# A change to a kernel

A Trainium2 kernel in Tile for eight cores. Each change is traced through the code before it is run; then its result is given, and at the end why.

## The inputs

From the reference program:

~~~python
kernel_name = 'mk_perceiver_d1_seqx_r2_02f293'
~~~

The reference program's inputs, by name, type and shape, before any split over the cores:

~~~text
x: bfloat16 [16, 64, 512]
ctx_768: bfloat16 [16, 512, 384]
L0_xattn_Wq: bfloat16 [512, 512]
L0_xattn_Wk: bfloat16 [384, 512]
L0_xattn_Wv: bfloat16 [384, 512]
L0_xattn_Wo: bfloat16 [512, 512]
L0_xattn_bo: bfloat16 [512]
L0_attn_Wq: bfloat16 [512, 512]
L0_attn_Wk: bfloat16 [512, 512]
L0_attn_Wv: bfloat16 [512, 512]
L0_attn_Wf: bfloat16 [16, 512]
L0_attn_Wg1: bfloat16 [32, 512]
L0_attn_Wg2: bfloat16 [512, 32]
L0_attn_ln_w: bfloat16 [512]
L0_attn_Wo: bfloat16 [512, 512]
L0_ffn_gate_w: bfloat16 [512, 8]
L0_ffn_w1: bfloat16 [8, 512, 2048]
L0_ffn_b1: bfloat16 [8, 2048]
L0_ffn_w2: bfloat16 [8, 2048, 512]
L0_ffn_b2: bfloat16 [8, 512]
~~~

## The kernel

This version passes the check below. Parts that the changes do not touch are left out, as marked.

~~~python
import numpy as np
import ml_dtypes
from concourse import bass, libnrt, mybir
from concourse import replica_groups as RG
from concourse.expressions import smin
BF = mybir.dt.bfloat16
F32 = mybir.dt.float32
I32 = mybir.dt.int32
U32 = mybir.dt.uint32
F16 = mybir.dt.float16
AF = mybir.ActivationFunctionType
OP = mybir.AluOpType
AX = mybir.AxisListType
ET = mybir.EngineType
CORES = ("core_a", "core_b", "hbm")
C0 = 320
PIECES = ((0, 2), (2, 3), (3, 4))
WMAX = 384
YW = 1216
def input_shard_spec():
    return {
        "x": (CORES, None, None),
        "ctx_768": (CORES, None, None),
        "L0_ffn_w1": (CORES, None, None),
        "L0_ffn_w2": (CORES, None, None),
        "L0_ffn_b1": (CORES, None),
        "L0_attn_Wq": (CORES, None),
        "L0_attn_Wk": (CORES, None),
        "L0_attn_Wv": (CORES, None),
        "L0_attn_Wo": (CORES, None),
    }
def _consts():
    idx = np.arange(128)
    ustrict = (idx[:, None] < idx[None, :]).astype(np.float32)
    e64 = np.zeros((128, 64), np.float32)
    e64[idx, idx % 64] = 1.0
    e0 = e64.copy()
    e0[:, 0] = 0.0
    packed = np.concatenate([ustrict, np.ones((128, 128), np.float32), e64, e0], axis=1)
    return packed.astype(ml_dtypes.bfloat16)
def kernel(tc, ins, outs):
    nc = tc.nc
    V, S, G, PE, SY = nc.vector, nc.scalar, nc.gpsimd, nc.tensor, nc.sync
# ... lines 44 to 46 left out
    with ctx:
        cp = ctx.enter_context(tc.sbuf_pool(name="persist", bufs=1))
        wk = ctx.enter_context(tc.sbuf_pool(name="work", bufs=2))
        order = ctx.enter_context(ExitStack())
        abctx = ExitStack()
        ab = abctx.enter_context(tc.sbuf_pool(name="ab", bufs=1))
        pk = _consts()
        cst_d = nc.inline_tensor(pk, name="cst")
        iota_d = nc.inline_tensor(np.tile(np.arange(1, 1025, dtype=np.float16), (128, 1)), name="iotac")
        io8_d = nc.inline_tensor(np.tile(np.arange(8, dtype=np.uint32), (128, 1)), name="iota8")
        cst = cp.tile([128, pk.shape[1]], BF, name="cst")
        idt = cp.tile([128, 128], BF, name="idt")
        id_d = nc.inline_tensor(np.eye(128, dtype=np.float32).astype(ml_dtypes.bfloat16), name="identc")
        ident = idt[:, :]
        ustr = cst[:, 0:128]
        ones = cst[:, 128:256]
        e64 = cst[:, 256:320]
        e0 = cst[:, 320:384]
        iota = cp.tile([128, 1024], F16, name="iota")
        io8 = cp.tile([128, 8], U32, name="io8")
        NG = 1024 + 64
        gwall = ab.tile([128, 8, NG], BF, name="gwall")
        xall = [cp.tile([128, 8, 256], BF, name=f"xall{i}") for i in range(2)]
        mall = cp.tile([128, 8, 16], BF, name="mall")
        PW = [128 * (p[1] - p[0]) for p in PIECES]
        NP = len(PIECES)
        yall = [cp.tile([128, 8, w], BF, name=f"yall{i}") for i, w in enumerate(PW)]
        fall = [cp.tile([128, 8, 256], BF, name=f"fall{i}") for i in range(2)]
        cc = ctx.enter_context(tc.collective(
            replica_groups=[list(range(8))], sems=4 + 2 * NP,
            shared_outs=[gwall[:], mall[:]] + [t[:] for t in xall + yall + fall]))
        ctxn = ab.tile([128, 8, 384], BF, name="ctxn")
        wkt = ab.tile([128, 3, 512], BF, name="wkt")
        wvt = ab.tile([128, 3, 512], BF, name="wvt")
        wqt = ab.tile([128, 4, 512], BF, name="wqt")
        wot = ab.tile([128, 4, 512], BF, name="wot")
        bot = ab.tile([1, 512], BF, name="bot")
        xb = cp.tile([128, 512], BF, name="xb")
        gwn = [ab.tile([128, 512], BF, name=f"gwn{i}") for i in range(2)]
        wfg = ab.tile([48, 512], BF, name="wfg")
        wg2 = ab.tile([128, 4, 32], BF, name="wg2")
        lnb = ab.tile([128, 512], BF, name="lnb")
        gatew = cp.tile([128, 4, 8], BF, name="gatew")
        gater = cp.tile([128, 8], BF, name="gater")
        b1n = cp.tile([16, 128], BF, name="b1n")
        b2n = cp.tile([8, 512], BF, name="b2n")
        w1 = cp.tile([128, 4, 2048], BF, name="w1")
        w2 = cp.tile([128, 16, 512], BF, name="w2")
        yT = cp.tile([128, 4, YW], BF, name="yT")
        hi = slice(64, 128)
        cin = ins["ctx_768"]
        SY.dma_start(out=idt[:], in_=id_d[:, :])
        S.dma_start(out=ctxn[:, 0:4, :], in_=cin[0].rearrange("(p n) d -> p n d", n=4))
        SY.dma_start(out=wkt[:], in_=ins["L0_xattn_Wk"].rearrange("(k p) f -> p k f", p=128))
        S.dma_start(out=ctxn[:, 4:8, :], in_=cin[1].rearrange("(p n) d -> p n d", n=4))
# ... lines 102 to 111 left out
        pid = nc.sync.partition_id()
# ... lines 113 to 122 left out
        nhalf = cp.tile([128, 8], F32, name="nhalf")
        G.memset(nhalf[:], -0.5)
        zer = cp.tile([128, 128], BF, name="zer")
# ... lines 126 to 128 left out
        def rsqrt(o, var, eps, op=OP.add):
            n = var.shape[-1]
            ve = wk.tile([128, 8], F32, name="ve", bufs=4)
            V.tensor_scalar(out=ve[:, 0:n], in0=var, scalar1=eps, scalar2=None, op0=op)
            G.tensor_tensor(out=o, in0=ve[:, 0:n], in1=nhalf[:, 0:n], op=OP.pow)
        def stats(src, eps, nm):
            st = wk.tile([128, 6], F32, name="st" + nm)
            mv = wk.tile([128, 2], F32, name="mv" + nm)
            rs = wk.tile([128, 1], F32, name="rs" + nm)
            V.bn_stats(out=st[:], in_=src)
            V.bn_aggr(out=mv[:], in_=st[:])
            rsqrt(rs[:], mv[:, 1:2], eps)
            return mv, rs
        def tp(dst_ps, src, k):
            PE.transpose(dst_ps, src, ident[0:k, 0:k])
        x2 = cp.tile([128, 512], F32, name="x2")
        x3 = cp.tile([128, 512], F32, name="x3")
        wfgT = ab.tile([128, 4, 48], BF, name="wfgT")
        wg2T = ab.tile([32, 512], BF, name="wg2T")
        b1T = cp.tile([128, 16], F32, name="b1T")
        gwmine = ab.tile([128, NG], BF, name="gwmine")
        gwc = cp.tile([128, 4, 8], F32, name="gwc")
        gch = cp.tile([128, 4, 8], BF, name="gch")
        gcl = cp.tile([128, 4, 8], BF, name="gcl")
# ... lines 153 to 155 left out
        def ptile(shape, dt=F32, name="mm"):
            return ps.tile(shape, dt, name=name, tag="mm", bufs=6)
        def ttile(shape, name="pt", dt=BF):
            return ps.tile(shape, dt, name=name, tag="pt", bufs=2)
        def transpose4(src, ncol=4, c0=0):
            pt = ttile([128, ncol, 128])
            for k in range(ncol):
                tp(pt[:, k, :], src[:, c0 + 128 * k:c0 + 128 * k + 128], 128)
            return pt
        def warm(n):
            wrm = ptile([128, 512])
            for _ in range(n):
                PE.matmul(wrm[:], zer[:, :], zmov, start=True, stop=True)
        ctxT = ab.tile([128, 3, 1024], BF, name="ctxT")
        kT = ab.tile([128, 4, 2, 512], BF, name="kT")
        vv = ab.tile([128, 8, 512], BF, name="vv")
        xn = ab.tile([128, 512], BF, name="xn")
        xnT = ab.tile([128, 4, 128], BF, name="xnT")
        DC, AC = V.tensor_copy, S.copy
        def ctx_t(b, d, ev):
            pt = ttile([128, 4, 128])
            for n in range(4):
                tp(pt[:, n, :], ctxn[:, 4 * b + n, 128 * d:128 * d + 128], 128)
            ev(ctxT[:, d, 512 * b:512 * b + 512], pt[:].rearrange("p a b -> p (a b)"))
        def kmm(pk_, m, b, d):
            PE.matmul(pk_[:], wkt[:, d, 128 * m:128 * m + 128], ctxT[:, d, 512 * b:512 * b + 512], start=d == 0, stop=d == 2)
        def vproj(n, ev):
            pv = ptile([128, 512])
            for d in range(3):
                PE.matmul(pv[:], ctxT[:, d, 128 * n:128 * n + 128], wvt[:, d, :], start=d == 0, stop=d == 2)
            ev(vv[:, n, :], pv[:])
        warm(9)
        G.tensor_tensor(out=gwn[1][hi, :], in0=gwn[1][hi, :], in1=lnb[hi, :], op=OP.mult)
# ... lines 189 to 201 left out
        mv1, rs1 = stats(xb[:], 1e-5, "1")
        def k1(m, ev):
            pk_ = ptile([128, 512])
            for d in range(3):
                kmm(pk_, m, 1, d)
            ev(kT[:, m, 1, :], pk_[:])
        k1(0, AC)
        k1(1, DC)
        V.tensor_scalar(out=xn[:], in0=xb[:], scalar1=mv1[:, 0:1], scalar2=rs1[:], op0=OP.subtract, op1=OP.mult)
# ... lines 211 to 214 left out
        qT = ab.tile([128, 4, 128], BF, name="qT")
# ... lines 216 to 219 left out
        V.tensor_scalar(out=qT[:], in0=pq[:], scalar1=0.125, scalar2=None, op0=OP.mult)
        cm = ab.tile([128, 4], F32, name="cm")
        cmb = ab.tile([128, 4], BF, name="cmb")
        jk = ab.tile([128, 512], BF, name="jk")
# ... lines 224 to 228 left out
        rsum = ab.tile([128, 8], F32, name="rsum")
        rrec = ab.tile([128, 8], F32, name="rrec")
        attnT = ab.tile([128, 8, 4, 128], BF, name="attnT")
        ats = {}
        def score(g):
            sps = [ptile([128, 512]) for _ in range(2)]
            for b0 in range(2):
                for u in range(2):
                    b = b0 ^ u
                    p0 = 64 * u
                    PE.matmul(sps[u][64 * b:64 * b + 64, :], qT[p0:p0 + 64, g, 64 * b:64 * b + 64], kT[p0:p0 + 64, g, b, :], start=True, stop=True)
            for u in range(2):
                h = 2 * g + u
                nm = wk.tile([128, 1], F32, name="nm", bufs=4)
                V.tensor_reduce(out=nm[:], in_=sps[u][:], axis=AX.X, op=OP.max, negate=True)
                at = wk.tile([128, 512], BF, name="at", bufs=4)
                S.activation(out=at[:], in_=sps[u][:], func=AF.Exp, bias=nm[:], scale=1.0, accum_out=rsum[:, h:h + 1])
                ats[h] = at
        def attn_t(h, ev):
            pt = transpose4(ats[h])
            ev(attnT[:, h, :, :], pt[:])
        score(0)
        pgm = ptile([128, 8])
        for k in range(4):
            PE.matmul(pgm[:], ones, gatew[:, k, :], start=k == 0, stop=k == 3)
        gmean = cp.tile([128, 8], F32, name="gmean")
        grc = cp.tile([128, 8], F32, name="grc")
        grh = cp.tile([128, 2, 8], BF, name="grh")
        V.tensor_scalar(out=gmean[:], in0=pgm[:], scalar1=1.0 / 512, scalar2=None, op0=OP.mult)
        G.tensor_tensor(out=grc[hi, :], in0=gater[hi, :], in1=gmean[hi, :], op=OP.subtract)
        G.tensor_copy(grh[hi, 0, :], grc[hi, :])
        G.tensor_tensor(out=grh[hi, 1, :], in0=grc[hi, :], in1=grh[hi, 0, :], op=OP.subtract)
        for i in range(2):
            pt = ptile([128, 4, 128])
            for k in range(4):
                PE.matmul(pt[:, k, :], gwn[i][:, 128 * k:128 * k + 128], ident, start=True, stop=False)
                PE.matmul(pt[:, k, :], cmb[:, i:i + 1].to_broadcast([128, 128]), ident, start=False, stop=True)
            (DC, AC)[i](gwmine[:, 512 * i:512 * i + 512], pt[:].rearrange("p a b -> p (a b)"))
        vproj(2, AC)
        pwg = ptile([128, 4, 8])
        for k in range(4):
            for j in range(2):
                PE.matmul(pwg[:, k, :], gwn[1][hi, 128 * k:128 * k + 128], grh[hi, j, :], start=j == 0, stop=False)
                PE.matmul(pwg[:, k, :], cmb[hi, 1:2].to_broadcast([64, 128]), grh[hi, j, :], start=False, stop=j == 1)
        AC(gwmine[:, 1024:1056], pwg[:].rearrange("p a b -> p (a b)"))
        V.tensor_tensor(out=gwmine[:, 1056:1088], in0=pwg[:].rearrange("p a b -> p (a b)"), in1=gwmine[:, 1024:1056], op=OP.subtract)
        incg = cc.remote_dma_broadcast_einops(gwall[:], gwmine[:], remote_sem=cc.sems[0], repeat="R p f -> S p R f")
        V.tensor_copy(w1[0:1, 0, 0:1], gwmine[0:1, 1087:1088])
        V.tensor_copy(w2[0:1, 0, 0:1], gwmine[0:1, 1087:1088])
        SY.dma_start(out=w1[:], in_=ins["L0_ffn_w1"][0].rearrange("(k p) f -> p k f", p=128))
        SY.dma_start(out=w2[:], in_=ins["L0_ffn_w2"][0].rearrange("(k p) f -> p k f", p=128))
        for i in range(2):
            G.memset(fall[i][:, 1:8, :], 0.0)
        dht = ab.tile([128, 16, 64], BF, name="dht")
        G.tensor_copy(dht[:], e64.unsqueeze(1).to_broadcast([128, 16, 64]))
        G.tensor_tensor(out=gwc[:], in0=gatew[:], in1=gmean[:].unsqueeze(1).to_broadcast([128, 4, 8]), op=OP.subtract)
        G.tensor_copy(gch[:], gwc[:])
        G.tensor_tensor(out=gcl[:], in0=gwc[:], in1=gch[:], op=OP.subtract)
        gv = gwall[:, :, 0:1024].rearrange("p r (a k m o) -> p r a k m o", a=2, k=4, m=2)
        gwg = gwall[:, :, 1024:1088].rearrange("p r (j c) -> p c r j", j=2)
        score(1)
        attn_t(0, DC)
        vproj(3, AC)
        attn_t(1, DC)
        vproj(4, AC)
        score(2)
        attn_t(2, AC)
        vproj(5, DC)
        attn_t(3, DC)
        vproj(6, AC)
        vproj(7, AC)
# ... lines 300 to 308 left out
        po = ptile([128, 8, 64])
        def av(h):
            for n in range(4):
                for b in range(2):
                    PE.matmul(po[64 * b:64 * b + 64, h, :], attnT[:, h, n, 64 * b:64 * b + 64], vv[:, 4 * b + n, 64 * h:64 * h + 64], start=n == 0, stop=n == 3)
        px = ptile([128, 512])
        pxt = ptile([128, 4, 128])
        on = ab.tile([128, 512], BF, name="on")
        oT = ab.tile([128, 4, 128], BF, name="oT")
        def on_half(u):
            c = slice(256 * u, 256 * u + 256)
            V.tensor_tensor(out=on[:, c].rearrange("p (h d) -> p h d", d=64), in0=po[:, 4 * u:4 * u + 4, :], in1=rrec[:, 4 * u:4 * u + 4].unsqueeze(2).to_broadcast([128, 4, 64]), op=OP.mult)
        def ot_half(u):
            pt = transpose4(on, 2, 256 * u)
            DC(oT[:, 2 * u:2 * u + 2, :], pt[:])
        def wo_half(u):
            for k in (2 * u, 2 * u + 1):
                PE.matmul(px[:], oT[:, k, :], wot[:, k, :], start=False, stop=k == 3)
            for m in range(4):
                c = slice(128 * m, 128 * m + 128)
                for k in (2 * u, 2 * u + 1):
                    PE.matmul(pxt[:, m, :], wot[:, k, c], oT[:, k, :], start=False, stop=m == 3 and k == 3)
# ... lines 331 to 342 left out
        junk = wk.tile([1, 1], F32, name="junk")
        S.activation(out=junk[:], in_=rsum[0:1, 7:8], func=AF.Silu)
# ... lines 345 to 357 left out
        x2T = ab.tile([128, 2, 4, 128], BF, name="x2T")
        st2 = wk.tile([128, 6], F32, name="st2")
        mv2 = wk.tile([128, 2], F32, name="mv2")
        rs2 = wk.tile([128, 1], F32, name="rs2")
        AC(x2T[:, 0], pxt[:])
        V.bn_stats(out=st2[:], in_=px[:])
        V.bn_aggr(out=mv2[:], in_=st2[:])
        rsqrt(rs2[:], mv2[:, 1:2], 1e-5)
        V.tensor_tensor(out=x2T[:, 1], in0=pxt[:], in1=x2T[:, 0], op=OP.subtract)
        AC(x2[:], px[:])
        cc.wait_inc(cc.sems[0], incg, acquire=[gwall[:]])
        xT = x2T[:, 0]
        rh2 = ab.tile([128, 1], F32, name="rh2")
        V.tensor_scalar(out=rh2[:], in0=rs2[:], scalar1=0.5, scalar2=None, op0=OP.mult)
        pz = ttile([128, 16], dt=F32)
        for k in range(4):
            PE.matmul(pz[:], xT[:, k, :], wfgT[:, k, 0:16], start=k == 0, stop=k == 3)
        def proj(a, i):
            pp = ptile([128, 8, 64])
            for k in range(4):
                PE.matmul(pp[:], xT[:, k, :], gv[:, :, a, k, i, :], start=k == 0, stop=k == 3)
            return pp[:].rearrange("p r o -> p (r o)")
        pk_, pq_ = proj(0, 1), proj(0, 0)
        sg = ab.tile([128, 16], F32, name="sg")
        sh = ab.tile([128, 16], BF, name="sh")
        sl = ab.tile([128, 16], BF, name="sl")
        kn = ab.tile([128, 512], BF, name="kn")
        qn = ab.tile([128, 512], BF, name="qn")
        S.activation(out=sg[:], in_=pz[:], func=AF.Tanh, scale=rh2[:])
        S.activation(out=kn[:], in_=pk_, func=AF.Silu, scale=rs2[:])
        V.tensor_scalar(out=sg[:], in0=sg[:], scalar1=0.5, scalar2=0.5, op0=OP.mult, op1=OP.add)
        DC(sh[:], sg[:])
        V.tensor_tensor(out=sl[:], in0=sg[:], in1=sh[:], op=OP.subtract)
        S.activation(out=qn[:], in_=pq_, func=AF.Silu, scale=rs2[:])
        pds = [ptile([128, 8, 64]) for _ in range(2)]
        def decay_mm(u):
            for h in range(8 * u, 8 * u + 8):
                for j, s_ in enumerate((sh, sl)):
                    for b in range(2):
                        r = slice(64 * b, 64 * b + 64)
                        PE.matmul(pds[u][r, h % 8, :], s_[r, h:h + 1].to_broadcast([64, 64]), e0[r, :], start=j == 0, stop=j == 1)
        decay_mm(0)
        kgT = ab.tile([128, 4, 128], BF, name="kgT")
        qgT = ab.tile([128, 4, 128], BF, name="qgT")
        k2 = ab.tile([128, 512], BF, name="k2")
        rk = ab.tile([128, 16], F32, name="rk")
# ... lines 404 to 414 left out
        dT = ab.tile([128, 16, 64], BF, name="dT")
        def scan(u):
            V.tensor_tensor_scan(out=dT[:, 8 * u:8 * u + 8, :].rearrange("p h t -> p (h t)"), data0=pds[u][:].rearrange("p h t -> p (h t)"),
                                 data1=dht[:, 8 * u:8 * u + 8, :].rearrange("p h t -> p (h t)"), initial=0.0, op0=OP.mult, op1=OP.add)
        scan(0)
        scan(1)
        an = ab.tile([128, 2, 4, 64], BF, name="an")
        am = ab.tile([128, 16, 64], BF, name="am")
# ... lines 423 to 434 left out
        vg = ab.tile([128, 512], BF, name="vg")
        S.activation(out=vg[:], in_=pv_, func=AF.Silu, scale=rs2[:])
        for j in (2, 3, 0, 1):
            V.tensor_tensor(out=amv[:, j], in0=an[:, j] if j < 2 else pas[j][:], in1=dTv[:, j], op=OP.mult)
        pg = ttile([32, 128], dt=F32)
        for k in range(4):
            PE.matmul(pg[:], wfgT[:, k, 16:48], xT[:, k, :], start=k == 0, stop=k == 3)
        g1T = ab.tile([32, 128], BF, name="g1T")
        AC(g1T[:], pg[:])
        pxl = ptile([128, 8])
        for j, (i, gc) in enumerate(((0, gch), (0, gcl), (1, gch))):
            for k in range(4):
                PE.matmul(pxl[:], x2T[:, i, k, :], gc[:, k, :], start=j == 0 and k == 0, stop=j == 2 and k == 3)
        lx = cp.tile([128, 8], F32, name="lx")
        pgg = ptile([128, 512])
        PE.matmul(pgg[:], g1T[:], wg2T[:], start=True, stop=True)
        tg = ab.tile([128, 512], BF, name="tg")
        S.activation(out=tg[:], in_=pgg[:], func=AF.Tanh, scale=rh2[:])
        AC(lx[:], pxl[:])
        wgs = ab.tile([128, 32], F32, name="wgs")
        wgh = ab.tile([128, 2, 32], BF, name="wgh")
        pt3 = ttile([128, 16])
        tp(pt3[:], b1n[:], 16)
        AC(b1T[:], pt3[:])
        vs = ab.tile([128, 16, 32], BF, name="vs")
        og = ab.tile([128, 512], BF, name="og")
        ogT = ab.tile([128, 4, 128], BF, name="ogT")
        pb = [ptile([128, 8, 32]) for _ in range(2)]
        for u in range(2):
            c = slice(8 * u, 8 * u + 8)
            V.tensor_tensor(out=vs[:, c, :], in0=vg[:, 256 * u:256 * u + 256].rearrange("p (h d) -> p h d", d=32), in1=rk[:, c].unsqueeze(2).to_broadcast([128, 8, 32]), op=OP.mult)
            for h in range(8):
                for b in range(2):
                    r = slice(64 * b, 64 * b + 64)
                    PE.matmul(pb[u][r, h, :], am[r, 8 * u + h, :], vs[r, 8 * u + h, :], start=True, stop=True)
        V.tensor_reduce(out=wgs[:], in_=gwg, axis=AX.XY, op=OP.add)
        for u in range(2):
            c = slice(256 * u, 256 * u + 256)
            V.scalar_tensor_tensor(out=og[:, c], in0=tg[:, c], scalar=1.0, in1=pb[u][:].rearrange("p h d -> p (h d)"), op0=OP.add, op1=OP.mult)
            pt = transpose4(og, 2, 256 * u)
            AC(ogT[:, 2 * u:2 * u + 2, :], pt[:])
        AC(wgh[:, 0, :], wgs[:])
        V.tensor_tensor(out=wgh[:, 1, :], in0=wgs[:], in1=wgh[:, 0, :], op=OP.subtract)
        S.activation(out=junk[:], in_=ogT[0:1, 3, 0:1], func=AF.Gelu)
        mv3, rs3 = stats(og[:], 4e-5, "3")
        pl = ptile([128, 8])
        for j in range(2):
            for k in range(4):
                PE.matmul(pl[:], ogT[:, k, :], wgh[:, j, 8 * k:8 * k + 8], start=j == 0 and k == 0, stop=j == 1 and k == 3)
        py = [ptile([128, 4, 64]) for _ in range(2)]
        for u in range(2):
            for k in range(4):
                PE.matmul(py[u][:], ogT[:, k, :], gv[:, 4 * u:4 * u + 4, 1, k, 1, :], start=k == 0, stop=k == 3)
        lg = cp.tile([128, 8], F32, name="lg")
        m8 = cp.tile([128, 8], F32, name="m8")
        i8 = cp.tile([128, 8], U32, name="i8")
        M12 = cp.tile([128, 2, 8], F32, name="M12")
        msend = cp.tile([128, 8, 16], BF, name="msend")
        V.scalar_tensor_tensor(out=lg[:], in0=pl[:], scalar=rs3[:], in1=lx[:], op0=OP.mult, op1=OP.add)
        V.max(out=m8[:], in_=lg[:])
        V.max_index(out=i8[:], in_max=m8[:], in_values=lg[:])
        V.tensor_tensor(out=M12[:], in0=io8[:].unsqueeze(1).to_broadcast([128, 2, 8]), in1=i8[:, 0:2].unsqueeze(2).to_broadcast([128, 2, 8]), op=OP.is_equal)
        V.tensor_tensor(out=msend[:], in0=M12[:, 0].unsqueeze(2).to_broadcast([128, 8, 16]), in1=M12[:, 1].unsqueeze(2).to_broadcast([128, 8, 16]), op=OP.add)
        inc1 = cc.remote_dma_broadcast_einops(mall[:], msend[:], remote_sem=cc.sems[1], rearrange="R p S f -> S p R f")
        st4 = wk.tile([128, 2, 6], F32, name="st4")
        mv4 = wk.tile([128, 2], F32, name="mv4")
        rs4 = wk.tile([128, 1], F32, name="rs4")
        for u in range(2):
            c = slice(256 * u, 256 * u + 256)
            V.scalar_tensor_tensor(out=x3[:, c], in0=py[u][:].rearrange("p r o -> p (r o)"), scalar=rs3[:], in1=x2[:, c], op0=OP.mult, op1=OP.add)
            V.bn_stats(out=st4[:, u, :], in_=x3[:, c])
        V.bn_aggr(out=mv4[:], in_=st4[:])
        rsqrt(rs4[:], mv4[:, 1:2], 1e-5)
        mine = cp.tile([128, 512], BF, name="mine")
        incx = []
        for i in range(2):
            c = slice(256 * i, 256 * i + 256)
            V.tensor_scalar(out=mine[:, c], in0=x3[:, c], scalar1=mv4[:, 0:1], scalar2=rs4[:], op0=OP.subtract, op1=OP.mult)
            incx.append(cc.remote_dma_broadcast_einops(xall[i][:], mine[:, c], remote_sem=cc.sems[2 + i], repeat="R p f -> S p R f"))
        warm(6)
        cc.wait_inc(cc.sems[1], inc1, acquire=[mall[:]])
        mr = mall[:, :, 0]
        mi = cp.tile([128, 8], BF, name="mi")
        V.tensor_tensor_scan(out=mi[:], data0=ones[:, 0:8], data1=mr, initial=0.0, op0=OP.mult, op1=OP.add)
        plr = ptile([128, 8])
        PE.matmul(plr[:], ustr, mr, start=True, stop=True)
        pof = ptile([128, 8])
        PE.matmul(pof[:], ones, mi[:], start=True, stop=True)
        ofi = cp.tile([1, 8], I32, name="ofi")
        wni = cp.tile([1, 7], I32, name="wni")
        V.tensor_scalar(out=wni[:], in0=pof[0:1, 0:7], scalar1=float(WMAX), scalar2=None, op0=OP.min)
        V.tensor_copy(ofi[:], pof[0:1, :])
        slr = cp.tile([128, 8], F32, name="slr")
        V.scalar_tensor_tensor(out=slr[:], in0=plr[:], scalar=1.0, in1=mr, op0=OP.add, op1=OP.mult)
        P = cp.tile([128, 8, 128], BF, name="P")
        for r in range(8):
            V.tensor_scalar(out=P[:, r, :], in0=iota[:, 0:128], scalar1=slr[:, r:r + 1], scalar2=None, op0=OP.is_equal)
        abctx.close()
        fp = ctx.enter_context(tc.sbuf_pool(name="ffnp", bufs=1))
        why = "counts of a 0/1 mask over 1024 tokens"
        pgx = [ptile([128, 512]) for d in range(4)]
        for d in range(4):
            PE.matmul(pgx[d][:], zer[:, :], zmov, start=True, stop=False)
        _, win = nc.values_load_multi_w_load_instructions(wni[0:1, 0:7], engines=[ET.PE], min_val=0, max_val=WMAX, skip_runtime_bounds_check_because=why, bass_reorder=False)
        cnt = nc.values_load(ofi[0:1, 7:8], min_val=0, max_val=1024, skip_runtime_bounds_check_because=why)
        for i in range(2):
            cc.wait_inc(cc.sems[2 + i], incx[i], acquire=[xall[i][:]])
        with tc.If(cnt > C0):
            mw = fp.tile([128, 8], BF, name="mw")
            sw = fp.tile([128, 8], F32, name="sw")
            Pw = fp.tile([128, 8, 128], BF, name="Pw")
            xw = fp.tile([128, 4, 128], BF, name="xw")
            hw = fp.tile([128, 16, 128], BF, name="hw")
            pg_ = ttile([128, 8], dt=F32)
            V.tensor_tensor(out=mw[:], in0=mi[:], in1=mr, op=OP.subtract)
            PE.matmul(pg_[:], ustr, mr, start=True, stop=False)
            PE.matmul(pg_[:], ones, mw[:], start=False, stop=True)
            V.scalar_tensor_tensor(out=sw[:], in0=pg_[:], scalar=1.0, in1=mr, op0=OP.add, op1=OP.mult)
            V.tensor_scalar(out=sw[:], in0=sw[:], scalar1=-float(C0), scalar2=None, op0=OP.add)
            with tc.For_i(C0, cnt, 128) as c0:
                for r in range(8):
                    V.tensor_scalar(out=Pw[:, r, :], in0=iota[:, 0:128], scalar1=sw[:, r:r + 1], scalar2=None, op0=OP.is_equal)
                V.tensor_scalar(out=sw[:], in0=sw[:], scalar1=-128.0, scalar2=None, op0=OP.add)
                px_ = ttile([128, 4, 128], dt=F32)
                for d in range(4):
                    for r in range(8):
                        PE.matmul(px_[:, d, :], xall[d // 2][:, r, 128 * (d % 2):128 * (d % 2) + 128], Pw[:, r, :], start=r == 0, stop=r == 7)
                V.tensor_copy(xw[:], px_[:])
                for f in range(16):
                    ph = ttile([128, 128], dt=F32)
                    for d in range(4):
                        PE.matmul(ph[:], w1[:, d, 128 * f:128 * f + 128], xw[:, d, :], start=d == 0, stop=d == 3)
                    S.activation(out=hw[:, f, :], in_=ph[:], func=AF.Gelu, bias=b1T[:, f:f + 1], scale=1.0)
                py_ = ttile([128, 4, 128], dt=F32)
                for d in range(4):
                    for f in range(16):
                        PE.matmul(py_[:, d, :], w2[:, f, 128 * d:128 * d + 128], hw[:, f, :], start=f == 0, stop=f == 15)
                V.tensor_copy(yT[:, :, bass.ds(c0, 128)], py_[:])
        xg = fp.tile([128, 4, C0], BF, name="xg")
        hT = fp.tile([128, 16, C0], BF, name="hT")
        ysend = [fp.tile([128, 8, w], BF, name=f"ysend{i}") for i, w in enumerate(PW)]
        pwT = fp.tile([128, 8, 128], BF, name="pwT")
        wT = fp.tile([8, 128], BF, name="wT")
        dlt = cp.tile([128, 1], F32, name="dlt")
        wa = cp.tile([128, 2], F32, name="wa")
        W = cp.tile([128, 8], F32, name="W")
        Wb = cp.tile([128, 8], BF, name="Wb")
        sll = cp.tile([128, 8], F32, name="sll")
        pw = fp.tile([128, 8, 128], BF, name="pw")
        for i in range(2):
            for r in range(8):
                for j in range(2):
                    d = 2 * i + j
                    dst = pgx[d][:, 0:128] if r == 0 else pgx[d][:, bass.ds(win[r - 1], 128)]
                    PE.matmul(dst, xall[i][:, r, 128 * j:128 * j + 128], P[:, r, :], start=False, stop=r == 7)
            for j in range(2):
                (DC, AC)[j](xg[:, 2 * i + j, :], pgx[2 * i + j][:, 0:C0])
        def w1mm(f, ph=None, ds=range(4)):
            ph = ph or ptile([128, C0])
            for d in ds:
                PE.matmul(ph[:], w1[:, d, 128 * f:128 * f + 128], xg[:, d, :], start=d == 0, stop=d == 3)
            if 3 in ds:
                S.activation(out=hT[:, f, :], in_=ph[:], func=AF.Gelu, bias=b1T[:, f:f + 1], scale=1.0)
            return ph
        phs = [w1mm(f, None, (0, 1)) for f in range(2)]
        for f in range(2):
            w1mm(f, phs[f], (2, 3))
        for f in range(2, 4):
            w1mm(f)
        V.scalar_tensor_tensor(out=dlt[:], in0=m8[:, 0:1], scalar=m8[:, 1:2], in1=rs4[:], op0=OP.subtract, op1=OP.mult)
        S.activation(out=dlt[:], in_=dlt[:], func=AF.Tanh, scale=0.5)
        V.tensor_scalar(out=wa[:, 0:1], in0=dlt[:], scalar1=0.5, scalar2=0.5, op0=OP.mult, op1=OP.add)
        V.tensor_scalar(out=wa[:, 1:2], in0=dlt[:], scalar1=-0.5, scalar2=0.5, op0=OP.mult, op1=OP.add)
        V.tensor_scalar(out=M12[:, 0], in0=M12[:, 0], scalar1=wa[:, 0:1], scalar2=None, op0=OP.mult)
        V.scalar_tensor_tensor(out=W[:], in0=M12[:, 1], scalar=wa[:, 1:2], in1=M12[:, 0], op0=OP.mult, op1=OP.add)
# ... lines 610 to 612 left out
        V.scalar_tensor_tensor(out=sll[:], in0=plc[:], scalar=1.0, in1=msend[:, :, 0], op0=OP.add, op1=OP.mult)
# ... lines 614 to 624 left out
        _, offs = nc.values_load_multi_w_load_instructions(ofi[0:1, 0:7], engines=[ET.PE], min_val=0, max_val=1024, skip_runtime_bounds_check_because=why, bass_reorder=False)
        for f in range(12, 16):
            w1mm(f)
        def out_mm(i, fs, pys):
            for f in fs:
                for d in range(*PIECES[i]):
                    PE.matmul(pys[d - PIECES[i][0]][:], w2[:, f, 128 * d:128 * d + 128], hT[:, f, :], start=f == 0, stop=f == 15)
        def y_evict(i, pys):
            lo, up = PIECES[i]
            if up - lo == 1:
                DC(yT[:, lo, 0:C0 // 2], pys[0][:, 0:C0 // 2])
                AC(yT[:, lo, C0 // 2:C0], pys[0][:, C0 // 2:])
            else:
                for d in range(lo, up):
                    (DC, AC)[d % 2](yT[:, d, 0:C0], pys[d - lo][:])
        def send_back(i, between=()):
            lo, up = PIECES[i]
            between = list(between)
            for r0 in range(0, 8, 2):
                if r0 and between:
                    between.pop(0)()
                pt = (ttile if r0 % 4 == 0 else ptile)([128, 2, PW[i]], dt=BF)
                for r in range(r0, r0 + 2):
                    for d in range(lo, up):
                        src = yT[:, d, 0:128] if r == 0 else yT[:, d, bass.ds(offs[r - 1], 128)]
                        PE.transpose(pt[:, r - r0, 128 * (d - lo):128 * (d - lo) + 128], src, ident)
                (DC, AC)[(r0 // 2) % 2](ysend[i][:, r0:r0 + 2, :], pt[:])
            return cc.remote_dma_broadcast_einops(yall[i][:], ysend[i][:], remote_sem=cc.sems[4 + i], rearrange="R p S f -> S p R f")
        def combine(i, inc, es=range(-1, 8), pf=None):
            lo, up = PIECES[i]
            if es[0] < 0:
                cc.wait_inc(cc.sems[4 + i], inc, acquire=[yall[i][:]])
                pf = ptile([128, PW[i]])
            for e in es:
                if e < 0:
                    PE.matmul(pf[:], wT[:], b2n[:, 128 * lo:128 * up], start=True, stop=False)
                else:
                    PE.matmul(pf[:], pwT[:, e, :], yall[i][:, e, :], start=False, stop=e == 7)
            if es[-1] == 7:
                V.tensor_tensor(out=fall[0 if i == 0 else 1][:, 0, 128 * (i == 2):128 * (i == 2) + PW[i]], in0=pf[:], in1=x3[:, 128 * lo:128 * up], op=OP.add)
            return pf
        def deliver():
            part = [(fall[0], slice(0, 256)), (fall[1], slice(0, 128)), (fall[1], slice(128, 256))]
            for arm in tc.SwitchCoreId([ET.Pool, ET.SP], n=128):
                rk_ = arm.logical % 8
                base = arm.logical - rk_
                dst = int(RG.logical_to_physical_core_id(base))
                pa_ = libnrt.PhysicalAddress.from_phys(dst)
                if rk_:
                    for i, (t, c) in enumerate(part):
                        cc.remote_dma(t[:, rk_, c], t[:, 0, c], remote_sem=cc.sems[4 + NP + i], pid=pa_.pnc, routing_id=pa_.rid,
                                      dma_engine_mask=RG.get_dma_mask_from_physical(arm.pa.phys, dst))
                else:
                    tot = sum(bin(RG.get_dma_mask_from_physical(int(RG.logical_to_physical_core_id(base + r)), dst)).count("1") for r in range(1, 8))
                    for i, (t, c) in enumerate(part):
                        cc.wait_inc(cc.sems[4 + NP + i], tot, acquire=[t[:, 1:8, c]])
                        if i != 1:
                            j = min(i, 1)
                            SY.dma_start(out=out[:, 256 * j:256 * j + 256].rearrange("(r p) f -> p r f", p=128), in_=t[:])
        py0 = [ptile([128, C0]) for _ in range(2)]
        out_mm(0, range(16), py0)
        y_evict(0, py0)
        py1 = [ptile([128, C0])]
        py2 = [ptile([128, C0])]
        out_mm(1, range(4), py1)
        inc0 = send_back(0, [lambda f=f: out_mm(1, range(f, f + 2), py1) for f in (4, 6, 8)])
# ... lines 691 to 704 left out
~~~

## The check

Each version is built for the chip and then run in the instruction-level simulator with its race detector on. The run must end, and the outputs must be finite and agree with the reference within bounds. A version can fail by a data race, a semaphore race, a deadlock, NaN or inf, wrong values, a read of memory that it has not written, or a refusal by the build. The simulator fills memory that was never written with NaN and refuses most reads of bytes that still belong to an earlier tile. Tile gives a tile its slot at its first write; tiles of one tag take their slots in the order in which the code first writes them, while other ready work may be reordered; a deadlock over slots is found when the kernel is built.

## Change 1, to the kernel above

~~~diff
--- before.py
+++ after.py
@@ -64,17 +64,18 @@
         e0 = cst[:, 320:384]
         iota = cp.tile([128, 1024], F16, name="iota")
         io8 = cp.tile([128, 8], U32, name="io8")
-        NG = 1024 + 64
+        NG = 1024 + 72
         gwall = ab.tile([128, 8, NG], BF, name="gwall")
-        xall = [cp.tile([128, 8, 256], BF, name=f"xall{i}") for i in range(2)]
+        xall = [cp.tile([128, 8, 128], BF, name=f"xall{i}") for i in range(4)]
+        rall = cp.tile([128, 8, 16], BF, name="rall")
         mall = cp.tile([128, 8, 16], BF, name="mall")
         PW = [128 * (p[1] - p[0]) for p in PIECES]
         NP = len(PIECES)
         yall = [cp.tile([128, 8, w], BF, name=f"yall{i}") for i, w in enumerate(PW)]
         fall = [cp.tile([128, 8, 256], BF, name=f"fall{i}") for i in range(2)]
         cc = ctx.enter_context(tc.collective(
-            replica_groups=[list(range(8))], sems=4 + 2 * NP,
-            shared_outs=[gwall[:], mall[:]] + [t[:] for t in xall + yall + fall]))
+            replica_groups=[list(range(8))], sems=7 + 2 * NP,
+            shared_outs=[gwall[:], mall[:], rall[:]] + [t[:] for t in xall + yall + fall]))
         ctxn = ab.tile([128, 8, 384], BF, name="ctxn")
         wkt = ab.tile([128, 3, 512], BF, name="wkt")
         wvt = ab.tile([128, 3, 512], BF, name="wvt")
@@ -253,11 +254,13 @@
             PE.matmul(pgm[:], ones, gatew[:, k, :], start=k == 0, stop=k == 3)
         gmean = cp.tile([128, 8], F32, name="gmean")
         grc = cp.tile([128, 8], F32, name="grc")
-        grh = cp.tile([128, 2, 8], BF, name="grh")
+        grh = cp.tile([128, 2, 9], BF, name="grh")
         V.tensor_scalar(out=gmean[:], in0=pgm[:], scalar1=1.0 / 512, scalar2=None, op0=OP.mult)
         G.tensor_tensor(out=grc[hi, :], in0=gater[hi, :], in1=gmean[hi, :], op=OP.subtract)
-        G.tensor_copy(grh[hi, 0, :], grc[hi, :])
-        G.tensor_tensor(out=grh[hi, 1, :], in0=grc[hi, :], in1=grh[hi, 0, :], op=OP.subtract)
+        G.memset(grh[hi, 0, 8:9], -1.0 / 512)
+        G.memset(grh[hi, 1, 8:9], 0.0)
+        G.tensor_copy(grh[hi, 0, 0:8], grc[hi, :])
+        G.tensor_tensor(out=grh[hi, 1, 0:8], in0=grc[hi, :], in1=grh[hi, 0, 0:8], op=OP.subtract)
         for i in range(2):
             pt = ptile([128, 4, 128])
             for k in range(4):
@@ -265,16 +268,16 @@
                 PE.matmul(pt[:, k, :], cmb[:, i:i + 1].to_broadcast([128, 128]), ident, start=False, stop=True)
             (DC, AC)[i](gwmine[:, 512 * i:512 * i + 512], pt[:].rearrange("p a b -> p (a b)"))
         vproj(2, AC)
-        pwg = ptile([128, 4, 8])
+        pwg = ptile([128, 4, 9])
         for k in range(4):
             for j in range(2):
                 PE.matmul(pwg[:, k, :], gwn[1][hi, 128 * k:128 * k + 128], grh[hi, j, :], start=j == 0, stop=False)
                 PE.matmul(pwg[:, k, :], cmb[hi, 1:2].to_broadcast([64, 128]), grh[hi, j, :], start=False, stop=j == 1)
-        AC(gwmine[:, 1024:1056], pwg[:].rearrange("p a b -> p (a b)"))
-        V.tensor_tensor(out=gwmine[:, 1056:1088], in0=pwg[:].rearrange("p a b -> p (a b)"), in1=gwmine[:, 1024:1056], op=OP.subtract)
+        AC(gwmine[:, 1024:1060], pwg[:].rearrange("p a b -> p (a b)"))
+        V.tensor_tensor(out=gwmine[:, 1060:1096], in0=pwg[:].rearrange("p a b -> p (a b)"), in1=gwmine[:, 1024:1060], op=OP.subtract)
         incg = cc.remote_dma_broadcast_einops(gwall[:], gwmine[:], remote_sem=cc.sems[0], repeat="R p f -> S p R f")
-        V.tensor_copy(w1[0:1, 0, 0:1], gwmine[0:1, 1087:1088])
-        V.tensor_copy(w2[0:1, 0, 0:1], gwmine[0:1, 1087:1088])
+        V.tensor_copy(w1[0:1, 0, 0:1], gwmine[0:1, 1095:1096])
+        V.tensor_copy(w2[0:1, 0, 0:1], gwmine[0:1, 1095:1096])
         SY.dma_start(out=w1[:], in_=ins["L0_ffn_w1"][0].rearrange("(k p) f -> p k f", p=128))
         SY.dma_start(out=w2[:], in_=ins["L0_ffn_w2"][0].rearrange("(k p) f -> p k f", p=128))
         for i in range(2):
@@ -285,7 +288,7 @@
         G.tensor_copy(gch[:], gwc[:])
         G.tensor_tensor(out=gcl[:], in0=gwc[:], in1=gch[:], op=OP.subtract)
         gv = gwall[:, :, 0:1024].rearrange("p r (a k m o) -> p r a k m o", a=2, k=4, m=2)
-        gwg = gwall[:, :, 1024:1088].rearrange("p r (j c) -> p c r j", j=2)
+        gwg = gwall[:, :, 1024:1096].rearrange("p r (j c) -> p c r j", j=2)
         score(1)
         attn_t(0, DC)
         vproj(3, AC)
@@ -445,14 +448,15 @@
         for j, (i, gc) in enumerate(((0, gch), (0, gcl), (1, gch))):
             for k in range(4):
                 PE.matmul(pxl[:], x2T[:, i, k, :], gc[:, k, :], start=j == 0 and k == 0, stop=j == 2 and k == 3)
-        lx = cp.tile([128, 8], F32, name="lx")
+        lx = cp.tile([128, 9], F32, name="lx")
+        V.tensor_scalar(out=lx[:, 8:9], in0=mv2[:, 0:1], scalar1=-1.0, scalar2=None, op0=OP.mult)
         pgg = ptile([128, 512])
         PE.matmul(pgg[:], g1T[:], wg2T[:], start=True, stop=True)
         tg = ab.tile([128, 512], BF, name="tg")
         S.activation(out=tg[:], in_=pgg[:], func=AF.Tanh, scale=rh2[:])
-        AC(lx[:], pxl[:])
-        wgs = ab.tile([128, 32], F32, name="wgs")
-        wgh = ab.tile([128, 2, 32], BF, name="wgh")
+        AC(lx[:, 0:8], pxl[:])
+        wgs = ab.tile([128, 36], F32, name="wgs")
+        wgh = ab.tile([128, 2, 36], BF, name="wgh")
         pt3 = ttile([128, 16])
         tp(pt3[:], b1n[:], 16)
         AC(b1T[:], pt3[:])
@@ -477,41 +481,49 @@
         V.tensor_tensor(out=wgh[:, 1, :], in0=wgs[:], in1=wgh[:, 0, :], op=OP.subtract)
         S.activation(out=junk[:], in_=ogT[0:1, 3, 0:1], func=AF.Gelu)
         mv3, rs3 = stats(og[:], 4e-5, "3")
-        pl = ptile([128, 8])
+        pl = ptile([128, 9])
         for j in range(2):
             for k in range(4):
-                PE.matmul(pl[:], ogT[:, k, :], wgh[:, j, 8 * k:8 * k + 8], start=j == 0 and k == 0, stop=j == 1 and k == 3)
+                PE.matmul(pl[:], ogT[:, k, :], wgh[:, j, 9 * k:9 * k + 9], start=j == 0 and k == 0, stop=j == 1 and k == 3)
         py = [ptile([128, 4, 64]) for _ in range(2)]
         for u in range(2):
             for k in range(4):
                 PE.matmul(py[u][:], ogT[:, k, :], gv[:, 4 * u:4 * u + 4, 1, k, 1, :], start=k == 0, stop=k == 3)
-        lg = cp.tile([128, 8], F32, name="lg")
+        lg = cp.tile([128, 9], F32, name="lg")
         m8 = cp.tile([128, 8], F32, name="m8")
         i8 = cp.tile([128, 8], U32, name="i8")
         M12 = cp.tile([128, 2, 8], F32, name="M12")
         msend = cp.tile([128, 8, 16], BF, name="msend")
         V.scalar_tensor_tensor(out=lg[:], in0=pl[:], scalar=rs3[:], in1=lx[:], op0=OP.mult, op1=OP.add)
-        V.max(out=m8[:], in_=lg[:])
-        V.max_index(out=i8[:], in_max=m8[:], in_values=lg[:])
+        mine = cp.tile([128, 512], BF, name="mine")
+        st4 = wk.tile([128, 2, 6], F32, name="st4")
+        mv4 = wk.tile([128, 2], F32, name="mv4")
+        rs4 = cp.tile([128, 1], F32, name="rs4")
+        rsend = cp.tile([128, 16], BF, name="rsend")
+        def x3_half(u):
+            c = slice(256 * u, 256 * u + 256)
+            V.scalar_tensor_tensor(out=x3[:, c], in0=py[u][:].rearrange("p r o -> p (r o)"), scalar=rs3[:], in1=x2[:, c], op0=OP.mult, op1=OP.add)
+            S.activation(out=mine[:, c], in_=x3[:, c], func=AF.Identity, bias=lg[:, 8:9], scale=1.0)
+        incx = [0] * 4
+        def gather_x(i):
+            incx[i] = cc.remote_dma_broadcast_einops(xall[i][:], mine[:, 128 * i:128 * i + 128], remote_sem=cc.sems[2 + i], repeat="R p f -> S p R f")
+        V.max(out=m8[:], in_=lg[:, 0:8])
+        x3_half(0)
+        V.max_index(out=i8[:], in_max=m8[:], in_values=lg[:, 0:8])
+        gather_x(0)
         V.tensor_tensor(out=M12[:], in0=io8[:].unsqueeze(1).to_broadcast([128, 2, 8]), in1=i8[:, 0:2].unsqueeze(2).to_broadcast([128, 2, 8]), op=OP.is_equal)
         V.tensor_tensor(out=msend[:], in0=M12[:, 0].unsqueeze(2).to_broadcast([128, 8, 16]), in1=M12[:, 1].unsqueeze(2).to_broadcast([128, 8, 16]), op=OP.add)
         inc1 = cc.remote_dma_broadcast_einops(mall[:], msend[:], remote_sem=cc.sems[1], rearrange="R p S f -> S p R f")
-        st4 = wk.tile([128, 2, 6], F32, name="st4")
-        mv4 = wk.tile([128, 2], F32, name="mv4")
-        rs4 = wk.tile([128, 1], F32, name="rs4")
+        x3_half(1)
+        for i in range(1, 4):
+            gather_x(i)
         for u in range(2):
-            c = slice(256 * u, 256 * u + 256)
-            V.scalar_tensor_tensor(out=x3[:, c], in0=py[u][:].rearrange("p r o -> p (r o)"), scalar=rs3[:], in1=x2[:, c], op0=OP.mult, op1=OP.add)
-            V.bn_stats(out=st4[:, u, :], in_=x3[:, c])
+            V.bn_stats(out=st4[:, u, :], in_=x3[:, 256 * u:256 * u + 256])
         V.bn_aggr(out=mv4[:], in_=st4[:])
         rsqrt(rs4[:], mv4[:, 1:2], 1e-5)
-        mine = cp.tile([128, 512], BF, name="mine")
-        incx = []
-        for i in range(2):
-            c = slice(256 * i, 256 * i + 256)
-            V.tensor_scalar(out=mine[:, c], in0=x3[:, c], scalar1=mv4[:, 0:1], scalar2=rs4[:], op0=OP.subtract, op1=OP.mult)
-            incx.append(cc.remote_dma_broadcast_einops(xall[i][:], mine[:, c], remote_sem=cc.sems[2 + i], repeat="R p f -> S p R f"))
-        warm(6)
+        G.tensor_copy(rsend[:], rs4[:].to_broadcast([128, 16]))
+        incr = cc.remote_dma_broadcast_einops(rall[:], rsend[:], remote_sem=cc.sems[6], repeat="R p f -> S p R f")
+        warm(5)
         cc.wait_inc(cc.sems[1], inc1, acquire=[mall[:]])
         mr = mall[:, :, 0]
         mi = cp.tile([128, 8], BF, name="mi")
@@ -532,20 +544,23 @@
         abctx.close()
         fp = ctx.enter_context(tc.sbuf_pool(name="ffnp", bufs=1))
         why = "counts of a 0/1 mask over 1024 tokens"
-        pgx = [ptile([128, 512]) for d in range(4)]
-        for d in range(4):
+        pgx = [ptile([128, 512]) for d in range(4)] + [ttile([128, 512], dt=F32)]
+        for d in range(5):
             PE.matmul(pgx[d][:], zer[:, :], zmov, start=True, stop=False)
         _, win = nc.values_load_multi_w_load_instructions(wni[0:1, 0:7], engines=[ET.PE], min_val=0, max_val=WMAX, skip_runtime_bounds_check_because=why, bass_reorder=False)
         cnt = nc.values_load(ofi[0:1, 7:8], min_val=0, max_val=1024, skip_runtime_bounds_check_because=why)
-        for i in range(2):
+        for i in range(4):
             cc.wait_inc(cc.sems[2 + i], incx[i], acquire=[xall[i][:]])
+        cc.wait_inc(cc.sems[6], incr, acquire=[rall[:]])
         with tc.If(cnt > C0):
             mw = fp.tile([128, 8], BF, name="mw")
+            rw = fp.tile([128, 8], F32, name="rw")
+            V.tensor_copy(rw[:], rall[:, :, 0])
             sw = fp.tile([128, 8], F32, name="sw")
             Pw = fp.tile([128, 8, 128], BF, name="Pw")
             xw = fp.tile([128, 4, 128], BF, name="xw")
             hw = fp.tile([128, 16, 128], BF, name="hw")
-            pg_ = ttile([128, 8], dt=F32)
+            pg_ = ptile([128, 8])
             V.tensor_tensor(out=mw[:], in0=mi[:], in1=mr, op=OP.subtract)
             PE.matmul(pg_[:], ustr, mr, start=True, stop=False)
             PE.matmul(pg_[:], ones, mw[:], start=False, stop=True)
@@ -553,19 +568,19 @@
             V.tensor_scalar(out=sw[:], in0=sw[:], scalar1=-float(C0), scalar2=None, op0=OP.add)
             with tc.For_i(C0, cnt, 128) as c0:
                 for r in range(8):
-                    V.tensor_scalar(out=Pw[:, r, :], in0=iota[:, 0:128], scalar1=sw[:, r:r + 1], scalar2=None, op0=OP.is_equal)
+                    V.tensor_scalar(out=Pw[:, r, :], in0=iota[:, 0:128], scalar1=sw[:, r:r + 1], scalar2=rw[:, r:r + 1], op0=OP.is_equal, op1=OP.mult)
                 V.tensor_scalar(out=sw[:], in0=sw[:], scalar1=-128.0, scalar2=None, op0=OP.add)
-                px_ = ttile([128, 4, 128], dt=F32)
+                px_ = ptile([128, 4, 128])
                 for d in range(4):
                     for r in range(8):
-                        PE.matmul(px_[:, d, :], xall[d // 2][:, r, 128 * (d % 2):128 * (d % 2) + 128], Pw[:, r, :], start=r == 0, stop=r == 7)
+                        PE.matmul(px_[:, d, :], xall[d][:, r, :], Pw[:, r, :], start=r == 0, stop=r == 7)
                 V.tensor_copy(xw[:], px_[:])
                 for f in range(16):
-                    ph = ttile([128, 128], dt=F32)
+                    ph = ptile([128, 128])
                     for d in range(4):
                         PE.matmul(ph[:], w1[:, d, 128 * f:128 * f + 128], xw[:, d, :], start=d == 0, stop=d == 3)
                     S.activation(out=hw[:, f, :], in_=ph[:], func=AF.Gelu, bias=b1T[:, f:f + 1], scale=1.0)
-                py_ = ttile([128, 4, 128], dt=F32)
+                py_ = ptile([128, 4, 128])
                 for d in range(4):
                     for f in range(16):
                         PE.matmul(py_[:, d, :], w2[:, f, 128 * d:128 * d + 128], hw[:, f, :], start=f == 0, stop=f == 15)
@@ -581,14 +596,22 @@
         Wb = cp.tile([128, 8], BF, name="Wb")
         sll = cp.tile([128, 8], F32, name="sll")
         pw = fp.tile([128, 8, 128], BF, name="pw")
-        for i in range(2):
+        rsb = fp.tile([128, C0], F32, name="rsb")
+        def window(d, r):
+            return pgx[d][:, 0:128] if r == 0 else pgx[d][:, bass.ds(win[r - 1], 128)]
+        def gather_mm(d):
             for r in range(8):
-                for j in range(2):
-                    d = 2 * i + j
-                    dst = pgx[d][:, 0:128] if r == 0 else pgx[d][:, bass.ds(win[r - 1], 128)]
-                    PE.matmul(dst, xall[i][:, r, 128 * j:128 * j + 128], P[:, r, :], start=False, stop=r == 7)
-            for j in range(2):
-                (DC, AC)[j](xg[:, 2 * i + j, :], pgx[2 * i + j][:, 0:C0])
+                PE.matmul(window(d, r), xall[d][:, r, :], P[:, r, :], start=False, stop=r == 7)
+        def gather_evict(d):
+            V.tensor_tensor(out=xg[:, d, :], in0=pgx[d][:, 0:C0], in1=rsb[:], op=OP.mult)
+        for d in range(3):
+            gather_mm(d)
+        for r in range(8):
+            PE.matmul(window(4, r), rall[:, r, 0:1].to_broadcast([128, 128]), P[:, r, :], start=False, stop=r == 7)
+        AC(rsb[:], pgx[4][:, 0:C0])
+        gather_mm(3)
+        for d in range(4):
+            gather_evict(d)
         def w1mm(f, ph=None, ds=range(4)):
             ph = ph or ptile([128, C0])
             for d in ds:
@@ -649,11 +672,11 @@
                         src = yT[:, d, 0:128] if r == 0 else yT[:, d, bass.ds(offs[r - 1], 128)]
                         PE.transpose(pt[:, r - r0, 128 * (d - lo):128 * (d - lo) + 128], src, ident)
                 (DC, AC)[(r0 // 2) % 2](ysend[i][:, r0:r0 + 2, :], pt[:])
-            return cc.remote_dma_broadcast_einops(yall[i][:], ysend[i][:], remote_sem=cc.sems[4 + i], rearrange="R p S f -> S p R f")
+            return cc.remote_dma_broadcast_einops(yall[i][:], ysend[i][:], remote_sem=cc.sems[7 + i], rearrange="R p S f -> S p R f")
         def combine(i, inc, es=range(-1, 8), pf=None):
             lo, up = PIECES[i]
             if es[0] < 0:
-                cc.wait_inc(cc.sems[4 + i], inc, acquire=[yall[i][:]])
+                cc.wait_inc(cc.sems[7 + i], inc, acquire=[yall[i][:]])
                 pf = ptile([128, PW[i]])
             for e in es:
                 if e < 0:
@@ -672,12 +695,12 @@
                 pa_ = libnrt.PhysicalAddress.from_phys(dst)
                 if rk_:
                     for i, (t, c) in enumerate(part):
-                        cc.remote_dma(t[:, rk_, c], t[:, 0, c], remote_sem=cc.sems[4 + NP + i], pid=pa_.pnc, routing_id=pa_.rid,
+                        cc.remote_dma(t[:, rk_, c], t[:, 0, c], remote_sem=cc.sems[7 + NP + i], pid=pa_.pnc, routing_id=pa_.rid,
                                       dma_engine_mask=RG.get_dma_mask_from_physical(arm.pa.phys, dst))
                 else:
                     tot = sum(bin(RG.get_dma_mask_from_physical(int(RG.logical_to_physical_core_id(base + r)), dst)).count("1") for r in range(1, 8))
                     for i, (t, c) in enumerate(part):
-                        cc.wait_inc(cc.sems[4 + NP + i], tot, acquire=[t[:, 1:8, c]])
+                        cc.wait_inc(cc.sems[7 + NP + i], tot, acquire=[t[:, 1:8, c]])
                         if i != 1:
                             j = min(i, 1)
                             SY.dma_start(out=out[:, 256 * j:256 * j + 256].rearrange("(r p) f -> p r f", p=128), in_=t[:])
~~~

### Trace

1. The hunks, in order.
 - Tiles: `NG` goes from 1088 to 1096. `xall` becomes four [128, 8, 128] tiles, `rall` [128, 8, 16] is new, and `sems` becomes 7 + 2·NP.
 - `grh` and `pwg` get a ninth column. `gwmine[:, 1024:1096]` and `gwg` are re-cut.
 - `lx`, `wgs`, `wgh`, `pl` and `lg` grow from 8 to 9 columns per group.
 - `x3_half`, `gather_x` and the `rsend`/`rall` broadcast on `cc.sems[6]` replace the normalise-then-send block. `rs4` moves to `cp`, and `warm(6)` becomes `warm(5)`.
 - `pgx` gains a fifth bank of tag "pt". The `If` body moves from `ttile` to `ptile`, and `rw` is new.
 - The gather becomes per-d, with `rsb` scaling the evicted values.
 - Semaphore bases 4 become 7.

2. Do the widths agree? `pwg` is [128, 4, 9], so flattened it has 36 columns. `gwmine[:, 1024:1060]` takes 36 and `1060:1096` takes 36, which ends exactly at NG = 1024 + 72. The dummy copies read column 1095, the last one. `gwg` splits 72 as (j=2, c=36), and its XY reduction over r and j yields 36, which is `wgs`. `pl` reads `9 * k:9 * k + 9`: k=0 gives 0:9, k=2 gives 18:27, k=3 gives 27:36. All are inside `wgh`.

3. Who writes `grh` column 8? `G.memset(grh[hi, 0, 8:9], -1.0 / 512)` and the 0.0 memset fill both j rows on partitions 64–127. The two other GpSimd instructions fill 0:8. The matmuls read only `grh[hi, j, :]`, so every byte is written. -1/512 is a power of two, exact in bf16. The operands are SBUF, legal for GpSimd.

4. Does column 9 give the mean? For each rank, `pwg[:, k, 8]` is -1/512 times the sum over its 64 output features of `gwn[1] + cmb`. Those are the same weights that `gv[..., 1, k, 1, :]` carries (second half of block k). Summing over eight ranks gives minus the mean over 512. Then `lg[:, 8] = rs3 * pl[:, 8] + lx[:, 8]`, where `lx[:, 8] = -mv2[:, 0]` and `mv2` is `bn_aggr` of `px`, the source of `x2`. Since x3 = rs3·py + x2, `lg[:, 8]` is -mean(x3). The sign and scale are right. `AC(lx[:, 0:8], pxl[:])` writes the other columns, so the 9-wide read of `lx` meets no unwritten byte.

5. The top-two search: `V.max` and `V.max_index` both read `lg[:, 0:8]`, so the mean column cannot win.

6. `x3_half`: VectorE reads one PSUM input, `py[u]`, and SBUF `x2`; ScalarE then writes `mine[:, c]` with a [128, 1] fp32 bias. Half 0 covers columns 0:256, so `gather_x(0)` reads 0:128 after its writer. `gather_x(1)` reads 128:256, also half 0; 2 and 3 come after `x3_half(1)`. The helpers between them use `mine`, `lg` and `x3` after those were created. Nothing later in the printed code rewrites `mine`, so no send reads overwritten bytes.

7. Semaphores: 0 weights, 1 mask, 2–5 x pieces, 6 rs, 7–9 y pieces, 10–12 delivery. With NP=3 that is 13 = 7 + 6. Each index from 0 to 9 has one broadcast stream and one wait. Could a hidden line still use an old base? Lines 691–704 are left out; the printed helpers own every visible `4 + i` and all became `7 + i`. No increment is shared between two waits.

8. Can a wait precede its own core's send? All four `gather_x`, `inc1` and `incr` are written before `cc.wait_inc(cc.sems[1], ...)`. The sends depend on `py`, `lg` and `rs4`, none of which depends on received x, mask or rs data. No cross-core cycle follows.

9. `rall`: is it written before use? `rsend` gets `rs4` broadcast to 16, and `repeat="R p f -> S p R f"` fills all [128, 8, 16] with the form `gwmine` uses. `cc.wait_inc(cc.sems[6], incr, acquire=[rall[:]])` precedes both the `If` and `window(4, r)`. `rall` and `rsend` live in `cp`, so `abctx.close()` does not free them.

10. PSUM slots: "mm" has six and "pt" two, eight banks. `pgx[0..3]` hold four mm slots and `pgx[4]` one pt slot ([128, 512] fp32 = 2048 bytes, one bank). The `If` now needs mm slots with two left. `pg_` takes one and is released by the `sw` instruction. `px_` takes the other, and `xw` releases it. `ph` f=0, f=1, middle f=8 and f=15 alternate on two slots, each released by its Gelu. `py_` follows. At most two are needed at once. `plr` and `pof` are read by `slr`, `wni`, `ofi` before the `If`. Had the old `ttile` stayed, one pt slot would be held; the move avoids that.

11. After the `If`: do `phs` ask for slots while `pgx` lives? `phs` come after all four `gather_evict`, which release the mm slots. `rsb` needs `pgx[4]`, whose eight matmuls follow d=0..2; no evict precedes `AC(rsb...)` in the code, and no matmul in that stretch needs a new slot. Lines 610–612 are left out, including `plc`; any pt tile there comes after `pgx[4]` is released.

12. Windows: `win` is at most 384, so 384 + 128 = 512 fits the bank. The zero matmul with start=True covers `pgx[4]` too (`range(5)`), so overlapping windows add onto zeros; r=0 writes 0:128, r=7 writes from `win[6]`. Column s holds the rs of the one token there: stationary `rall[:, r, 0:1]` broadcast to 128 columns, moving `P`. Empty columns get 0, and `xg` gets 0·0, finite.

13. Legality: `gather_evict` has one PSUM input, with fp32 `rsb` from SBUF. `Pw`'s two pointer scalars `sw` and `rw` are both fp32; the Trainium skill states that two [P, 1] scalars in one Vector instruction must share a dtype. `rw` exists for exactly that.

14. Values: rs rounded to bf16 adds a relative error of at most 2^-8 per token, the order of the bf16 rounding already in `mine`. The loop path rounds `Pw` to the same bf16 rs. Gates keep fp32 `rs4`, now in `cp`. `xall[d][:, r, :]` matches the old half-slices.

15. Space: `xall` totals 8192 bytes as before. Additions are 256 (`rall`), 32, 128 (`gwall`), 1280 (`rsb`) and small change.

16. Weighing: no certain fault is met. The riskiest new access is `pgx[4]` in the pt ring beside the `If`'s mm tiles; `pg_ = ptile([128, 8])` and its companions close it. Residual risks are the hidden lines and extra PE window addresses. The forecast is that the version passes.

Verdict before the run: it passes the check (chance of passing: 77 in 100).

### Result

The version deadlocked.

~~~text
concourse.bass_interp.DeadlockException: Deadlock detected!
Tile mm_1070 (needed by I-1062, BassTileConditionalBlock from kernel.py::555) is waiting for a slot of tag 'mm' (without tag= or offset=, a tile's tag is its name) of pool 'psA' (bufs=6); only 4 of that tag's slots are held (by mm_1025, mm_1026, mm_1027, mm_1028), but this control-flow block can't start until as many are free as its body uses.
If the tiles on a line above must be live at the same time, raise bufs= for their tag or give some of them another tag.
Core 0, ins I-1307, InstMatmult from kernel.py::604 deadlocked waiting for instruction I-1062, BassTileConditionalBlock from kernel.py::555 to start in instruction I-1307
Core 0, ins I-1308, InstMatmult from kernel.py::604 deadlocked waiting for instruction I-1307, InstMatmult from kernel.py::604 to start in instruction I-1308
Core 0, ins I-1309, InstMatmult from kernel.py::604 deadlocked waiting for instruction I-1308, InstMatmult from kernel.py::604 to start in instruction I-1309
Core 0, ins I-1312, InstMatmult from kernel.py::604 deadlocked waiting for instruction I-1311, InstMatmult from /op
~~~

## Trying a fix

Step 10 counts live tiles only. `mm_1070` belongs to the conditional block I-1062, the `If`, which starts only when as many slots of tag 'mm' are free as its whole body uses. The four held slots, `mm_1025` to `mm_1028`, are `pgx[0..3]`; they are released by `gather_evict`, after the block, so at most two of six are free. The body first writes `pg_`, `px_`, sixteen `ph` and `py_`, nineteen tiles in that ring, so its use is more than two and likely all six. The matmuls I-1307 to I-1309 wait behind the block, and the evictions behind them: a cycle. The change's move of these tiles from `ttile` to `ptile` set it off. A repair that keeps these nineteen tiles in one ring needs a ring that nothing holds across the block. Returning only the body to "pt" would meet the same rule, since `pgx[4]` holds one of its two slots. So, with the body back in "pt", `pgx[4]` moves to "mm", where five of six fit.

~~~diff
--- before.py
+++ after.py
@@ -545,5 +545,5 @@
         fp = ctx.enter_context(tc.sbuf_pool(name="ffnp", bufs=1))
         why = "counts of a 0/1 mask over 1024 tokens"
-        pgx = [ptile([128, 512]) for d in range(4)] + [ttile([128, 512], dt=F32)]
+        pgx = [ptile([128, 512]) for d in range(5)]
         for d in range(5):
             PE.matmul(pgx[d][:], zer[:, :], zmov, start=True, stop=False)
@@ -561,5 +561,5 @@
             xw = fp.tile([128, 4, 128], BF, name="xw")
             hw = fp.tile([128, 16, 128], BF, name="hw")
-            pg_ = ptile([128, 8])
+            pg_ = ttile([128, 8], dt=F32)
             V.tensor_tensor(out=mw[:], in0=mi[:], in1=mr, op=OP.subtract)
             PE.matmul(pg_[:], ustr, mr, start=True, stop=False)
@@ -571,5 +571,5 @@
                     V.tensor_scalar(out=Pw[:, r, :], in0=iota[:, 0:128], scalar1=sw[:, r:r + 1], scalar2=rw[:, r:r + 1], op0=OP.is_equal, op1=OP.mult)
                 V.tensor_scalar(out=sw[:], in0=sw[:], scalar1=-128.0, scalar2=None, op0=OP.add)
-                px_ = ptile([128, 4, 128])
+                px_ = ttile([128, 4, 128], dt=F32)
                 for d in range(4):
                     for r in range(8):
@@ -577,9 +577,9 @@
                 V.tensor_copy(xw[:], px_[:])
                 for f in range(16):
-                    ph = ptile([128, 128])
+                    ph = ttile([128, 128], dt=F32)
                     for d in range(4):
                         PE.matmul(ph[:], w1[:, d, 128 * f:128 * f + 128], xw[:, d, :], start=d == 0, stop=d == 3)
                     S.activation(out=hw[:, f, :], in_=ph[:], func=AF.Gelu, bias=b1T[:, f:f + 1], scale=1.0)
-                py_ = ptile([128, 4, 128])
+                py_ = ttile([128, 4, 128], dt=F32)
                 for d in range(4):
                     for f in range(16):
~~~

With the patch nothing holds a "pt" slot across the `If`, and its body uses only that ring, as in the passing kernel. Five `pgx` tiles hold five of six "mm" slots; `plr` and `pof` are released by readers that need none of them, and `phs` follow the evictions. The bank total stays eight. The remaining risk is a fault hidden behind the deadlock: seven more window addresses on TensorE, the new sends, or the bf16 scale's values. Chance of passing: 83 in 100.

The patched version passed the check.

The run confirms that the block can start with its PSUM tiles in "pt" and five `pgx` tiles in "mm", and that no second fault was hidden; the patched version was not run on a chip. It cures the fault for the check. It gives up the move of the body's tiles to "mm" and one more "mm" slot while `pgx[4]` is live. That "pt" alone would have been refused, and the "likely all six", were not tested.

## Why change 1 failed

The deciding rule is in the message: a control-flow block cannot start until as many slots of a tag are free as its body uses. The message does not print how many that is.

The kernel before the change kept the two rings apart. The body used `ttile` (`bufs=2`), while the `pgx` tiles open across the `If` held only "mm" slots, so the block did not compete with them.

On a chip. The build stops while the instructions are being ordered, so no program exists and nothing reaches a chip.

The trace in hindsight. Step 10 went wrong. It counted live tiles inside the body ("At most two are needed at once") and took that as the number of free slots the block needs before it can start, without checking how a block claims them. Reuse inside the body was not the fault: before the change, and again in the patched version, the same tiles share the two "pt" slots.

The language's rule that an `If` is scheduled as one discrete unit was a hint; the message adds the rule on free slots.

Step 10's remark that the move "avoids" a held "pt" slot was half the comparison: a ring with one slot held was exchanged for a ring with four held. Putting `pgx[4]` in "mm" leaves none held in the body's ring. Step 11 examined the code after the block but never asked whether the block could start. Step 16 then offered the faulty line, `pg_ = ptile([128, 8])`, as the closing one.

To carry over. When a change moves tiles of an `If` or loop body to another pool tag, do not count only the tiles live at one time: while other tiles hold slots of that tag across the block, a body that names more tiles of the tag than are free can be refused its start. Tiles whose last readers are kept behind the block cannot free slots for it.
